# A change to a kernel

A Trainium2 kernel in raw Bass. Each change is traced through the code before it is run; then its result is given, and at the end why.

## The inputs

From the reference program:

~~~python
kernel_name = 'mk_gnn_preln_d1_gnn_r64_00b106'
_drawn_inputs = setup_inputs
def setup_inputs(seed: int=0):
    np.random.seed(seed)
    _w = jnp.asarray
    def _rec_inputs():
        import jax
        import jax.numpy as jnp
        _gk = jax.random.key(seed)
        x = -0.0003713 + 1 * jax.random.normal(jax.random.fold_in(_gk, 1), (100000, 128), jnp.float32)
        src = jax.random.randint(jax.random.fold_in(_gk, 2), (25000,), 0, 100000, jnp.int32)
        dst = jnp.minimum((100000 * jax.random.uniform(jax.random.fold_in(_gk, 3), (25000,)) ** 2.0).astype(jnp.int32), 99999)
        _o = jnp.argsort(dst, stable=True)
        src = src[_o]
        dst = dst[_o]
        return (x, src, dst)
    x, src, dst = _rec_inputs()
    def _L0_gnn_setup():
        import jax, jax.numpy as jnp
        import numpy as np
        N = 100000
        E = 15625
        D_IN = 128
        D_OUT = 128
        key = jax.random.key(seed)
        ks = jax.random.split(key, 6)
        ego_embedding = jax.random.normal(ks[0], (N, D_IN), dtype=jnp.float32)
        norm = jax.random.uniform(ks[1], (N, 1), dtype=jnp.float32)
        src = jax.random.randint(ks[2], (E,), 0, N, dtype=jnp.int32)
        dst = jax.random.randint(ks[3], (E,), 0, N, dtype=jnp.int32)
        s = 1.0 / np.sqrt(D_IN)
        W1 = jax.random.uniform(ks[4], (D_IN, D_OUT), dtype=jnp.float32, minval=-s, maxval=s)
        W2 = jax.random.uniform(ks[5], (D_IN, D_OUT), dtype=jnp.float32, minval=-s, maxval=s)
        return {'ego_embedding': ego_embedding, 'norm': norm, 'src': src, 'dst': dst, 'W1': W1, 'W2': W2}
    _L0_gnn_all = _L0_gnn_setup()
    _L0_gnn_in = {k: v for k, v in _L0_gnn_all.items() if k in ('W1', 'W2')}
    del _L0_gnn_all
    return {'x': x, 'src': src, 'dst': dst, 'L0_gnn_W1': _L0_gnn_in['W1'], 'L0_gnn_W2': _L0_gnn_in['W2']}
def setup_inputs(seed=0):
    import zlib
    import numpy as np
    out = dict(_drawn_inputs(seed))
    spreads = {}
    factors = {'L0_gnn_W2': 3.703}
    for name, (base, spread) in spreads.items():
        noise = np.random.default_rng([zlib.crc32(name.encode()), seed]).standard_normal(out[name].shape)
        drawn = base * np.exp(spread * noise) if base else spread * noise
        out[name] = jnp.asarray(drawn.astype(out[name].dtype))
    for name, factor in factors.items():
        out[name] = (out[name] * factor).astype(out[name].dtype)
    return out
~~~

## The kernel

This version passes the check below. Parts that the changes do not touch are left out, as marked.

~~~python
from contextlib import ExitStack
import numpy as np
import concourse.bass as bass
from concourse import mybir
ALU = mybir.AluOpType
ACT = mybir.ActivationFunctionType
AX = mybir.AxisListType
F32 = mybir.dt.float32
F16 = mybir.dt.float16
BF16 = mybir.dt.bfloat16
I32 = mybir.dt.int32
P = 128
D = 128
EPS = 1e-5
NORM_MIN = 1e-12
SLOPE = 0.2
TD = 16
TE = 4
TS = TD + 2 * TE
NZ = 4
NQ = TD // 4
BUFS = 4
XBUFS = 12
UN = 12
class Step:
    def __init__(self, blk, r):
        self.blk, self.r = blk, r
    def __call__(self, d=0):
        return self.blk * UN + (self.r + d)
    def buf(self, d=0, n=BUFS):
        return (self.r + d) % n
    def dma(self, d=0, per=1, n=BUFS):
        return (self.blk * (UN // n) + ((self.r + d) // n + 1)) * (16 * per)
def gnn_preln_kernel(nc, x, src, dst, W1, W2, out):
# ... lines 35 to 42 left out
    Q = G // 2
    QW = 2 * P
# ... lines 45 to 47 left out
    RW = G
    RL = E - (P - 1) * RW
    assert 0 < RL <= RW and 2 * RW + TE <= 512
    BEYOND = 1 << 17
# ... lines 52 to 55 left out
    srcd = nc.dram_tensor("src_rows", [Q, QW], F32).ap()
# ... lines 57 to 64 left out
    with ExitStack() as ctx:
        def sb(name, shape, dt=F32):
            return ctx.enter_context(nc.sbuf_tensor(name, shape, dt))
        def sem(name):
            return ctx.enter_context(nc.semaphore(name))
        def sems(name, n=BUFS):
            return [sem(f"{name}{i}") for i in range(n)]
        ident = sb("ident", [P, P])
        nident = sb("nident", [P, P])
        w1 = sb("w1", [P, D])
        w2 = sb("w2", [P, D])
        eps = sb("eps", [P, 1])
        ones = sb("ones", [1, 1])
        xin = sb("xin", [P, BUFS, TD * D])
        ybuf = sb("ybuf", [P, BUFS, TD * D])
        xo = sb("xo", [P, 2, TD * D])
        ct = sb("ct", [P, 2, 4 * D])
# ... lines 82 to 85 left out
        first = sb("first", [P, 1])
        ftab = sb("ftab", [P, 2, RW], F16)
        fcar = sb("fcar", [P, 2], F16)
        edge = sb("edge", [P, 2])
        fcarf = sb("fcarf", [P, 1])
        s4 = sb("s4", [P, Q, 2])
# ... lines 92 to 99 left out
        msg = sb("msg", [P, 2, TE * D])
        ye = sb("ye", [P, BUFS, TE * D])
        oe = sb("oe", [P, BUFS, TE, D])
        bst = sb("bst", [P, 2, TS * 3])
        mean = bst[:, :, 1::3]
        m2 = bst[:, :, 2::3]
        guard = sb("guard", [P, BUFS, TD + TE])
        spread = sb("spread", [P, 2, 2 * TE])
        bia = sb("bia", [P, 2, 2 * TE])
        ss = sb("ss", [P, BUFS, TD + TE])
        d2 = sb("d2", [P, TD + 3 * TE])
        dd = sb("dd", [P, TD + 3 * TE])
        rd = sb("rd", [P, 2, TD + 3 * TE])
        junk = sb("junk", [P, TD + TE, D], BF16)
        cjk = sb("cjk", [P, TE, RW], BF16)
        idx = sb("idx", [P, STEPS, 3, 2, 2], I32)
        idl = sb("idl", [P, Q, 2], I32)
        nd = sb("nd", [P, Q, 2])
# ... lines 118 to 123 left out
        endc = sb("endc", [Q, 7])
        flr = sb("flr", [Q, 1])
        fli = sb("fli", [1, 1], I32)
        ucol = sb("ucol", [Q, 1])
        umax = sb("umax", [1, 1])
        ufli = sb("ufli", [1, 1], I32)
        lrow = sb("lrow", [P, 2, 2 * D])
# ... lines 131 to 136 stand in the diff
        fdd = xo[:, 1, 5 * QW + 2 * RW:5 * QW + 3 * RW].bitcast(I32)
        masks = xin[:, 0, :].rearrange("p (k w) -> p k w", k=4)
        crow, crowf, cjunk, cio = (xin[:, 1, k * CW:(k + 1) * CW] for k in range(4))
        cioi = xin[:, 2, 0:CW].bitcast(I32)
        crowi = crow.bitcast(I32)
        place = xin[:, 2, CW:CW + 1].bitcast(I32)
        placek = xin[:, 2, CW + 1:CW + 5]
        tie = xin[:, 2, CW + 5:CW + 9]
        guardi = xin[0:1, 2, CW + 9:CW + 10].bitcast(I32)
        thr, dcf, cacc, rank = (xin[:, 2, 3 * P * 2 + k * G:3 * P * 2 + (k + 1) * G] for k in range(4))
        ecol = xin[:, 3, 0:3 * G].bitcast(I32).rearrange("p (g c) -> p g c", c=3)
        estage = xin[:, 3, 3 * G:3 * G + 6].bitcast(I32).rearrange("p (b c) -> p b c", b=2)
        pt = ctx.enter_context(nc.psum_tensor("pt", [P, 2, 512], F32))
        pu = ctx.enter_context(nc.psum_tensor("pu", [P, 2, 512], F32))
        pe_s = ctx.enter_context(nc.psum_tensor("pe_s", [P, 512], F32))
        pe_d = ctx.enter_context(nc.psum_tensor("pe_d", [P, 512], F32))
        acc = ctx.enter_context(nc.psum_tensor("acc", [P, 512], F32))
        pe_x = ctx.enter_context(nc.psum_tensor("pe_x", [P, 512], F32))
        pe_m = pe_s
        sums = acc[:, 0:BUFS * (TD + TE)].rearrange("p (b t) -> p b t", b=BUFS)
        turned = [pt[:, 0, :], pt[:, 1, :], pu[:, 0, :], pu[:, 1, :], pe_s[:]]
        s_filled = sem("s_filled")
        s_nat = sem("s_nat")
        s_w = sem("s_w")
# ... lines 161 to 166 left out
        s_carryrow = sem("s_carryrow")
        s_late = sem("s_late")
        s_ends = sem("s_ends")
        s_carry = sem("s_carry")
        s_firstc = sem("s_firstc")
        s_firsts = sem("s_firsts")
        s_totalrow = sem("s_totalrow")
        s_totals = sem("s_totals")
        s_natf = sem("s_natf")
        s_turn = sem("s_turn")
        s_idx = sem("s_idx")
        s_nfd = sem("s_nfd")
        s_fd = sem("s_fd")
# ... lines 180 to 185 stand in the diff
        u_begin = sem("u_begin")
        u_iota = sem("u_iota")
        u_pad = sem("u_pad")
        u_cols = sem("u_cols")
        u_guard = sem("u_guard")
        u_row = sem("u_row")
# ... lines 192 to 197 left out
        x_loaded = sems("x_loaded")
        x_loaded2 = sems("x_loaded2_")
# ... lines 200 to 206 left out
        dg_chain = sem("dg_chain")
        dg_done = sem("dg_done")
# ... lines 209 to 213 left out
        bn_done = sem("bn_done")
# ... lines 215 to 224 left out
        t_done = sem("t_done")
        t_evac = sem("t_evac")
        m_done = sem("m_done")
# ... lines 228 to 239 left out
        def steps(eng, do, last):
# ... lines 241 to 245 left out
            for i in range(LOOPS * UN, last + 1):
                do(Step(LOOPS, i - LOOPS * UN), i)
        def has(i, d):
            return i is None or 0 <= i + d < STEPS
        def whole(n):
            return [(0, n // 16 * 16), (n // 16 * 16, n)] if n % 16 else [(0, n)]
        def chunk(t, s, i, d):
            if i is not None and i + d == STEPS - 1:
                return t[(STEPS - 1) * CH:N, :].rearrange("(p t) f -> p (t f)", t=TD), whole(LASTP)
            return t[bass.ds(s(d) * CH, CH), :].rearrange("(p t) f -> p (t f)", t=TD), whole(P)
# ... lines 256 to 259 left out
        def _(sp):
            sp.dma_start(w1[:], W1).then_inc(s_w, 16)
            sp.dma_start(w2[:], W2).then_inc(s_w, 16)
            sp.wait_ge(s_filled, 1)
            flat = lambda t, a, b, q: t[a:b].rearrange("(q w) -> q w", q=q)
            for row, shift in ((0, 0), (2, 1), (3, None)):
                rows_of = flat(src, 0, QF * QW, QF) if shift is None else flat(dst, shift, QF * QW + shift, QF)
                for lo, hi in whole(QF):
                    sp.dma_start(nat[lo:hi, row, :], rows_of[lo:hi]).then_inc(s_nat, 16)
            sp.dma_start(nat[1:QF, 1, :], flat(dst, QW - 1, QF * QW - 1, QF - 1)).then_inc(s_nat, 16)
            sp.dma_start(nat[0:1, 1, 1:QW], flat(dst, 0, QW - 1, 1)).then_inc(s_nat, 16)
            sp.dma_start(nat[QF:Q, 0, 0:QR], flat(dst, QF * QW, E, 1)).then_inc(s_nat, 16)
            sp.dma_start(nat[QF:Q, 1, 0:QR + 1], flat(dst, QF * QW - 1, E, 1)).then_inc(s_nat, 16)
            sp.dma_start(nat[QF:Q, 2, 0:QR - 1], flat(dst, QF * QW + 1, E, 1)).then_inc(s_nat, 16)
            sp.dma_start(nat[QF:Q, 3, 0:QR], flat(src, QF * QW, E, 1)).then_inc(s_nat, 16)
            for a, at in ((0, 0), (1, 1)):
                for lo, hi in ((0, 112), (112, P - 1)):
                    sp.dma_start(fdp[at + lo:at + hi, a, :], flat(dst, lo * RW, hi * RW, hi - lo)).then_inc(s_fd, 16)
            sp.dma_start(fdp[P - 1:P, 0, 0:RL], flat(dst, (P - 1) * RW, E, 1)).then_inc(s_fd, 16)
            sp.dma_start(fdp[0:1, 1, 0:RL], flat(dst, (P - 1) * RW, E, 1)).then_inc(s_fd, 16)
# ... lines 280 to 285 stand in the diff
            def load_srow(s, d):
                sp.dma_start(
                    srow[:, s.buf(d), :],
                    src_flat[bass.ds(s(d) * (TE * P), TE * P)].rearrange("(o w) -> o w", o=1).to_broadcast([P, TE * P]),
                ).then_inc(srow_loaded[s.buf(d)], 16)
            for i in range(3):
                load_srow(Step(0, 0), i)
            sp.wait_ge(s_late, 1)
            sp.dma_start(flagd, fli[:]).then_inc(s_flag, 16)
            def do(s, i):
# ... lines 296 to 306 stand in the diff
                    ).then_inc(same_loaded[s.buf()], 16)
                if has(i, 3):
                    if has(i, -1):
                        sp.wait_ge(ge_done, s())
                    load_srow(s, 3)
                if has(i, -4):
                    sp.wait_ge(f_done, s(-3))
                    dst_rows, parts = chunk(out, s, i, -4)
                    for lo, hi in parts:
                        sp.dma_start(dst_rows[lo:hi], xo[lo:hi, s.buf(-4, 2), :]).then_inc(out_stored[s.buf(-4)], 16)
                    sp.dma_start(lated[bass.ds(s(-4) * (2 * P), 2 * P), :].rearrange("(h p) w -> p h w", h=2),
                                 oe[:, s.buf(-4), :, :].rearrange("p (h t) f -> p h (t f)", h=2)
                                 ).then_inc(late_stored[s.buf(-4)], 16)
            steps(sp, do, STEPS + 3)
            for b in range(BUFS):
                n = len(range(b, STEPS, BUFS))
                sp.wait_ge(out_stored[b], 16 * n + (more(STEPS - 1, 0) if b == (STEPS - 1) % BUFS else 0))
                sp.wait_ge(late_stored[b], 16 * n)
        @block.gpsimd
        def _(pool):
            pool.memset(ident[:], 0.0).then_inc(s_zero, 1)
# ... lines 328 to 330 left out
            pool.affine_select(out=ident[:], in_=ident[:], compare_op=ALU.not_equal, fill=1.0, base=0,
# ... lines 332 to 334 left out
            with pool.If(unsorted > 0):
                pool.wait_ge(u_begin, 1)
                for a, row in enumerate((0, 3)):
# ... lines 338 to 351 left out
                def load_chunk(c):
                    pool.dma_start(crowi, padded[0, bass.ds(c * CW, CW)].rearrange("(o w) -> o w", o=1)
                                   .to_broadcast([P, CW])).then_inc(u_row, 16)
# ... lines 355 to 385 left out
                pool.wait_ge(s_fd, 16 * 6)
# ... lines 387 to 391 left out
            pool.wait_ge(s_idx, 1)
# ... lines 393 to 454 left out
            with pool.If(late > 0):
                def bring(q, b):
                    pool.tensor_copy(lstage[:, b, :], idl[:, bass.ds(q, 1), :].rearrange("p o h -> p (o h)")
                                     ).then_inc(lstaged, 1)
                    pool.dma_start(lrow[:, b, :], lated[bass.ds(q * P, P), :]).then_inc(late_got[b], 16)
                def put(q, b, times, first=False, last=False):
                    pool.wait_ge(late_got[b], times * 16 + 16)
                    if not first:
# ... lines 463 to 466 left out
                    for h in range(2):
                        scatter(lrow[:, b, h * D:(h + 1) * D], lstage[:, b, h:h + 1], late_put)
                bring(0, 0)
                put(0, 0, 0, first=True)
                with pool.Fori(0, Q // 2 - 1) as half:
                    put(half * 2 + 1, 1, half)
                    put(half * 2 + 2, 0, half + 1)
# ... lines 474 to 477 left out
        def _(dve):
            link = [0]
            def chain(ins):
                link[0] += 1
                ins.then_inc(s_ch, 1)
                dve.wait_ge(s_ch, link[0])
            dve.memset(fdp[:, 0, :], BEYOND)
            dve.memset(fdp[:, 1, :], BEYOND)
# ... lines 486 to 492 stand in the diff
            dve.memset(guard[:], NORM_MIN * NORM_MIN)
            dve.memset(d2[:], 1.0)
            dve.memset(spread[:], 1.0 / D)
            dve.wait_ge(s_iota, 1)
            dve.tensor_scalar(ioq, iotai[0:Q, :], 1.0, None, ALU.add)
            chain(dve.tensor_scalar(rowi[:, 1:2], rowi[:, 0:1], 1, None, ALU.logical_shift_right))
            dve.tensor_scalar(lim[:], rowi[:, 1:2], float(CH), float(CH - 1), ALU.mult, ALU.add)
            dve.wait_ge(s_ident, 1)
            dve.tensor_scalar(nident[:], ident[:], -1.0, None, ALU.mult).then_inc(s_const, 1)
            dve.wait_ge(s_nat, 16 * (6 + 3 * len(whole(QF))))
            dve.scalar_tensor_tensor(flf, nat[:, 1, :], 0.0, nat[:, 0, :], ALU.add, ALU.is_gt, accum_out=ucol[:]
                                     ).then_inc(s_unsorted, 1)
            def local(chain):
                dve.tensor_copy(natf[:, 0, :], nat[:, 3, :])
                chain(dve.tensor_copy(df, nat[:, 0, :]))
                dve.tensor_scalar(natf[:, 1, :], df, float(N - 1), None, ALU.min)
                chain(dve.tensor_tensor(nf, nat[:, 0, :], nat[:, 1, :], ALU.is_equal))
                dve.tensor_tensor(nl, nat[:, 0, :], nat[:, 2, :], ALU.is_equal)
                dve.tensor_copy(nf16[:], nf)
                chain(dve.tensor_tensor_scan(cloc, nf, onesq, 0.0, ALU.mult, ALU.add))
                dve.tensor_copy(endc[:, 0:1], cloc[:, QW - 1:QW])
                dve.tensor_copy(endc[:, 2:3], nf[:, 0:1])
                dve.scalar_tensor_tensor(endc[:, 1:2], cloc[:, QW - 1:QW], float(QW), nf[:, 0:1],
                                         ALU.is_equal, ALU.mult)
                chain(dve.tensor_tensor(fsm, cloc, ioq, ALU.is_equal))
                chain(dve.tensor_scalar(flf, df, lim[:, 0:1], None, ALU.is_gt))
                chain(dve.tensor_tensor(natf[:, 7, :], flf, nl, ALU.max))
                chain(dve.scalar_tensor_tensor(natf[:, 3, :], natf[:, 7, :], PAD, df, ALU.mult, ALU.add))
                chain(dve.tensor_scalar(natf[:, 7, :], flf, -1.0, 1.0, ALU.mult, ALU.add))
                chain(dve.tensor_tensor(flf, natf[:, 7, :], nl, ALU.max))
                chain(dve.scalar_tensor_tensor(natf[:, 4, :], flf, PAD, df, ALU.mult, ALU.add))
                chain(dve.tensor_scalar(flf, natf[:, 4, :], float(N), None, ALU.is_lt))
                chain(dve.tensor_reduce(endc[:, 4:5], flf, AX.X, ALU.max))
# ... lines 526 to 532 left out
            with dve.If(unsorted > 0):
# ... lines 534 to 542 left out
                for k in range(4):
                    last = dve.tensor_scalar(placek[:, k:k + 1], place, float(k * P), None, ALU.add)
# ... lines 545 to 549 left out
                uchain(dve.tensor_scalar(thr, dcf, 0.5, None, ALU.add))
                before = ulink[0]
                each = 1 + G + 4 + 2
                with dve.Fori(0, GP // CW) as c:
# ... lines 554 to 558 left out
                    with dve.Fori(0, G) as g:
                        dve.wait_ge(u_ch, c * each + g + (before + 1))
                        dve.tensor_scalar(cjunk, crowf, thr[:, bass.ds(g, 1)], None, ALU.is_lt, ALU.add,
                                          accum_out=cacc[:, bass.ds(g, 1)]).then_inc(u_ch, 1)
                    for k in range(4):
                        dve.wait_ge(u_ch, c * each + (before + 1 + G + k))
                        dve.scalar_tensor_tensor(cjunk, crowf, dcf[:, bass.ds(c * 4 + k, 1)], masks[:, k, :],
                                                 ALU.is_equal, ALU.mult, accum_out=tie[:, k:k + 1]).then_inc(u_ch, 1)
                    dve.wait_ge(u_ch, c * each + (before + 1 + G + 4))
                    dve.tensor_tensor(rank, rank, cacc, ALU.add).then_inc(u_ch, 1)
                    dve.wait_ge(u_ch, c * each + (before + 2 + G + 4))
                    dve.tensor_tensor(rank[:, bass.ds(c * 4, 4)], rank[:, bass.ds(c * 4, 4)], tie, ALU.add
                                      ).then_inc(u_ch, 1)
                dve.wait_ge(u_ch, GP // CW * each + before)
                dve.tensor_scalar(ecol[:, :, 0], rank, 1.0, None, ALU.add).then_inc(u_rank, 1)
                dve.wait_ge(u_rank, 1)
# ... lines 575 to 586 stand in the diff
            chain(dve.tensor_reduce(rows[0:1, 5, 0:1], pe_s[0:1, 3 * P:3 * P + Q], AX.X, ALU.max))
            dve.tensor_copy(fli[:], rows[0:1, 5, 0:1]).then_inc(s_late, 1)
# ... lines 589 to 635 stand in the diff
                if k == 0:
                    dve.wait_ge(lk_done, s(d) * 2 + (half + 1))
                one = dve.tensor_scalar(cjk[:, half * 2 + k, :], pe_x[:, k * RW:(k + 1) * RW],
                                        s4f[:, bass.ds(s(d) * TE + (half * 2 + k), 1)], None,
                                        ALU.is_equal, ALU.add, accum_out=cnt[:, half * 2 + k:half * 2 + k + 1])
                if k == 1:
                    one.then_inc(cnt_done, 1)
            def degrees(s, d):
                dve.wait_ge(cnt_done, s(d) * 2 + 2)
                dve.scalar_tensor_tensor(deg[:], cnt[:], 1.0, pe_x[:, 2 * RW:2 * RW + TE], ALU.max, ALU.add
                                         ).then_inc(dg_chain, 1)
            def norms_of(s, d):
                dve.wait_ge(dg_chain, s(d + 1))
                dve.tensor_tensor(spread[:, s.buf(d, 2), 0:TE], deg[:], ndf[:, bass.ds(s(d) * TE, TE)], ALU.mult
                                  ).then_inc(dg_done, 1)
            def edge_spread(s, d):
                dve.wait_ge(dg_done, s(d + 1))
                dve.wait_ge(edge_bn_done, s(d + 1))
                dve.scalar_tensor_tensor(d2[:, TD + TE:TD + 3 * TE], m2[:, s.buf(d, 2), TD:TS], EPS * D,
                                         spread[:, s.buf(d, 2), :], ALU.add, ALU.mult).then_inc(d2_ready, 1)
            def edge_bias(s, d):
# ... lines 657 to 672 stand in the diff
                b = s.buf(d)
                if first == 0:
                    dve.wait_ge(x_loaded[b], s.dma(d) + more(i, d))
                for t in range(first, last, 2):
                    if t == TD // 2:
                        dve.wait_ge(x_loaded2[b], s.dma(d) + more(i, d))
                    pair = row_pair(s, d, t, xin[:, b, t * D:(t + 2) * D].rearrange("p (r f) -> p f r", r=2))
                if last == TD:
                    pair.then_inc(bn_done, 1)
            def stats_edges(s, d, k):
                e = s.buf(d, XBUFS)
                at = k % 2 * 2
                if k == 0:
                    dve.wait_ge(xs_got[e], s.dma(d, TE, XBUFS))
                if k == 2:
                    dve.wait_ge(xd_got[e], s.dma(d, TE, XBUFS))
                rows_in = (xs, xd)[k // 2]
                pair = row_pair(s, d, TD + 2 * k, rows_in[:, e, at:at + 2, :].rearrange("p r f -> p f r"))
                if k == 3:
                    pair.then_inc(edge_bn_done, 1)
            def stats_guard(s, d):
                dve.wait_ge(bn_done, s(d + 1))
                dve.tensor_scalar(guard[:, s.buf(d), 0:TD], m2[:, s.buf(d, 2), 0:TD], NORM_MIN * NORM_MIN / D,
                                  EPS * NORM_MIN * NORM_MIN, ALU.mult, ALU.add)
            def out_edges(s, first, last):
                b, e = s.buf(-2), s.buf(-2, XBUFS)
                for t in range(first, last):
                    dve.scalar_tensor_tensor(oe[:, b, t, :], ye[:, b, t * D:(t + 1) * D], rd[:, s.buf(0, 2), TD + t:TD + t + 1],
                                             xd[:, e, t, :], ALU.mult, ALU.add)
            def out_dense(s, first, last):
                b = s.buf(-2)
                for t in range(first, last):
                    f = slice(t * D, (t + 1) * D)
                    dve.scalar_tensor_tensor(xo[:, s.buf(-2, 2), f], ybuf[:, b, f], rd[:, s.buf(0, 2), t:t + 1],
                                                   xin[:, b, f], ALU.mult, ALU.add)
            def leaky_quarter(s, q):
                yq = ybuf[:, s.buf(-1), q * 512:(q + 1) * 512]
# ... lines 710 to 720 stand in the diff
            edge_bias(Step(0, 0), 0)
            def do(s, i):
                if has(i, -1):
                    b, h, hp = s.buf(-1), s.buf(-1, 2), s.buf(-2, 2)
                    dve.wait_ge(et_done, s())
                    dve.wait_ge(same_loaded[b], s.dma(-1))
# ... lines 727 to 733 left out
                    dve.tensor_tensor_scan(agg[:, h, :], same[:, b, :], pe_s[:], start, ALU.mult, ALU.add
                                           ).then_inc(scan_done, 1)
                if has(i, -1):
                    dve.wait_ge(u_evac, s() * NQ)
# ... lines 738 to 740 left out
                    dve.tensor_tensor(prod[:, h, :], agg[:, h, :], hdt[:, h, :], ALU.mult).then_inc(prod_done, 1)
                if has(i, 1):
                    stats_edges(s, 1, 0)
                if has(i, 2):
                    count_one(s, 2, 0, 0)
                if has(i, -1):
                    leaky_quarter(s, 1)
                if has(i, 1):
                    stats_edges(s, 1, 1)
                if has(i, 2):
                    count_one(s, 2, 0, 1)
                if has(i, 1):
                    stats_edges(s, 1, 2)
# ... lines 754 to 766 left out
                if has(i, 1) and has(i, -1):
                    dve.wait_ge(t_done, s() * NQ)
# ... lines 769 to 807 left out
                if has(i, 1):
                    stats_guard(s, 1)
                if has(i, -2):
                    out_dense(s, 8, 9)
                if has(i, 2):
                    count_one(s, 2, 1, 0)
                if has(i, -2):
                    out_dense(s, 9, 10)
                if has(i, 2):
                    count_one(s, 2, 1, 1)
                if has(i, -2):
                    out_dense(s, 10, 11)
                if has(i, 2):
                    degrees(s, 2)
                if has(i, -2):
                    out_dense(s, 11, 12)
                if has(i, 2):
                    norms_of(s, 2)
                if has(i, -2):
                    b, f = s.buf(-2), slice((TD - NZ) * D, TD * D)
                    dve.wait_ge(z_done, s(-1))
                    dve.tensor_tensor(xo[:, s.buf(-2, 2), f], ybuf[:, b, f], xin[:, b, f], ALU.add).then_inc(f_done, 1)
                if has(i, -1):
                    mb = msg[:, s.buf(-1, 2), :]
                    dve.wait_ge(msg_done, s())
                    dve.scalar_tensor_tensor(ye[:, s.buf(-1), :], mb, SLOPE, mb, ALU.mult, ALU.max
# ... lines 834 to 836 left out
        def _(act):
            def row_signs(s, d, i=None):
                h = s.buf(d, 2)
                act.wait_ge(srow_loaded[s.buf(d)], s.dma(d))
                if i is None or i + d >= 2:
                    act.wait_ge(lk_done, s(d - 1) * 2)
# ... lines 843 to 859 stand in the diff
                def relu_rows(to, rows, scale, bias):
                    for t in range(TE):
                        last = act.activation(to[:, t, :], rows[:, t, :], ACT.Relu, bias=bias[:, t:t + 1],
                                              scale=scale[:, t:t + 1])
                    return last
                def squares(d, first, last):
                    b = s.buf(d)
                    for t in range(first, last):
                        act.activation(junk[:, t, :], ybuf[:, b, t * D:(t + 1) * D], ACT.Square,
                                       accum_out=sums[:, b, t:t + 1])
                if has(i, -1):
# ... lines 871 to 874 left out
                    act.copy(hdt[:, s.buf(-1, 2), :], pe_d[:]).then_inc(hdt_done, 1)
# ... lines 876 to 881 left out
                if has(i, -2):
                    squares(-2, 13, TD)
# ... lines 884 to 887 left out
                if has(i, 3):
                    row_signs(s, 3, i)
                if has(i, -2):
                    b = s.buf(-2)
                    act.wait_ge(ye_done, s(-1))
                    for t in range(TE):
                        last = act.activation(junk[:, TD + t, :], ye[:, b, t * D:(t + 1) * D], ACT.Square,
                                              accum_out=sums[:, b, TD + t:TD + t + 1])
# ... lines 896 to 909 left out
                act.activation(dd[:], d2[:], ACT.Sqrt).then_inc(dd_ready, 1)
# ... lines 911 to 919 left out
                if has(i, -2):
                    act.wait_ge(rd_ready, s(2))
                    for t in range(TD - NZ, TD):
                        row = ybuf[:, s.buf(-2), t * D:(t + 1) * D]
# ... lines 924 to 938 left out
        def _(pe):
            pe.wait_ge(s_const, 1)
            pe.wait_ge(s_unsorted, 1)
            pe.matmul(pe_x[0:1, 0:Q], ucol[:, 0:1], ident[0:Q, 0:Q], start=True, stop=True).then_inc(s_urow, 1)
            pe.wait_ge(s_endc, 1)
            for a, row in enumerate((0, 1, 3, 4)):
                for h in range(2):
                    last = pe.transpose(turned[a][:, h * P:h * P + Q], natf[:, row, h * P:(h + 1) * P], ident[0:Q, 0:Q])
            last.then_inc(s_turn, 1)
# ... lines 948 to 968 stand in the diff
                    pe.wait_ge(ge_done, s(d + 1))
                    if i is None or i + d > 0:
                        pe.wait_ge(dg_chain, s(d))
                if half or i is None or i + d > 0:
                    pe.wait_ge(cnt_done, s(d) * 2 + half)
                for k in range(2):
                    edges = slice((half * 2 + k) * P, (half * 2 + k + 1) * P)
                    for part in range(2):
                        last = pe.matmul(pe_x[:, k * RW:(k + 1) * RW], ge[:, h, 0, edges], ftab[:, part, :],
                                         start=part == 0, stop=part == 1)
                if half:
                    for k in range(TE):
                        for sign in range(2):
# ... lines 982 to 1002 stand in the diff
                        pe.wait_ge(u_evac, s() * NQ + (q - 1))
                    for t in range(4):
                        f = slice(t * D, (t + 1) * D)
# ... lines 1006 to 1021 stand in the diff
                    pe.wait_ge(prod_done, s())
                    for t in range(TE):
                        f = slice(t * D, (t + 1) * D)
                        pe.matmul(pe_m[:, f], hdt[:, h, f], w1[:], start=True, stop=False)
                        pe.matmul(pe_m[:, f], agg[:, h, f], w1[:], start=False, stop=False)
                        last = pe.matmul(pe_m[:, f], prod[:, h, f], w2[:], start=False, stop=True)
                    last.then_inc(em_done, 1)
                if has(i, 2):
                    lookup(s, 2, 1)
                if has(i, 0):
# ... lines 1032 to 1038 left out
                    for t in range(TE):
                        f = slice(t * D, (t + 1) * D)
                        pe.transpose(pe_s[:, f], hs[:, h, t, :], ident[:])
                        last = pe.transpose(pe_d[:, f], hd[:, h, t, :], ident[:])
# ... lines 1043 to 1057 left out
~~~

## The check

Each version is built for the chip and then run in the instruction-level simulator with its race detector on. The run must end, and the outputs must be finite and agree with the reference within bounds. A version can fail by a data race, a semaphore race, a deadlock, NaN or inf, wrong values, a read of memory that it has not written, or a refusal by the build. The simulator fills memory that was never written with NaN and refuses most reads of bytes that still belong to an earlier tile.

## Change 1, to the kernel above

~~~diff
--- before.py
+++ after.py
@@ -131,6 +131,7 @@
         nat = xo[0:Q, 1, 0:5 * QW].bitcast(I32).rearrange("q (a w) -> q a w", a=5)
         natf = xo[0:Q, 0, :].rearrange("q (a w) -> q a w", a=8)
         df, nf, nl, cloc, fsm, flf, onesq, ioq = (ye[0:Q, k // 2, k % 2 * QW:(k % 2 + 1) * QW] for k in range(8))
+        lsm = df
         rows = ybuf[0:1, 0, 0:9 * P].rearrange("o (r p) -> o r p", r=9)
         iotai = oe[:, 0, :, :].rearrange("p t f -> p (t f)")[:, 0:QW].bitcast(I32)
         fdp = xo[:, 1, 5 * QW:5 * QW + 2 * RW].bitcast(I32).rearrange("p (a w) -> p a w", a=2)
@@ -180,6 +181,8 @@
         s_ftab = sem("s_ftab")
         s_first = sem("s_first")
         s_flag = sem("s_flag")
+        s_s4 = sem("s_s4")
+        s_eps = sem("s_eps")
         s_unsorted = sem("s_unsorted")
         s_urow = sem("s_urow")
         s_uflag = sem("s_uflag")
@@ -280,6 +283,13 @@
             sp.wait_ge(s_endc, 1)
             sp.dma_start(nfd, nf16[:]).then_inc(s_nfd, 16)
             sp.dma_start(srcd, natf[:, 0, :]).then_inc(s_nfd, 16)
+            def load_x(s, i):
+                src_rows, parts = chunk(x, s, i, 0)
+                for half, loaded in enumerate((x_loaded, x_loaded2)):
+                    f = slice(half * TD * D // 2, (half + 1) * TD * D // 2)
+                    for lo, hi in parts:
+                        sp.dma_start(xin[lo:hi, s.buf(), f], src_rows[lo:hi, f]).then_inc(loaded[s.buf()], 16)
+            load_x(Step(0, 0), 0)
             sp.wait_ge(s_nfd, 32)
             same_flat = nfd.rearrange("q w -> (q w)")
             src_flat = srcd.rearrange("q w -> (q w)")
@@ -296,11 +306,8 @@
                 if has(i, 0):
                     if has(i, -4):
                         sp.wait_ge(f_done, s(-3))
-                    src_rows, parts = chunk(x, s, i, 0)
-                    for half, loaded in enumerate((x_loaded, x_loaded2)):
-                        f = slice(half * TD * D // 2, (half + 1) * TD * D // 2)
-                        for lo, hi in parts:
-                            sp.dma_start(xin[lo:hi, s.buf(), f], src_rows[lo:hi, f]).then_inc(loaded[s.buf()], 16)
+                    if i != 0:
+                        load_x(s, i)
                     sp.dma_start(
                         same[:, s.buf(), :],
                         same_flat[bass.ds(s() * (TE * P), TE * P)].rearrange("(o w) -> o w", o=1).to_broadcast([P, TE * P]),
@@ -486,7 +493,7 @@
             dve.memset(nat[:, 0, :], int(PAD))
             dve.memset(nat[:, 1:3, :], -1)
             dve.memset(nat[:, 3, :], 0).then_inc(s_filled, 1)
-            dve.memset(eps[:], EPS)
+            dve.memset(eps[:], EPS).then_inc(s_eps, 1)
             dve.memset(ones[:], 1.0)
             dve.memset(rows, 0.0)
             dve.memset(onesq, 1.0)
@@ -575,12 +582,27 @@
                 dve.wait_ge(u_back, 112)
                 local(lambda ins: uchain(ins, GP // CW * each))
             dve.tensor_copy(endc[:, 3:4], endc[:, 0:1]).then_inc(s_endc, 1)
+            dve.wait_ge(s_fd, 16 * 6)
+            chain(dve.tensor_scalar(fdp[:], fdp[:], BEYOND, None, ALU.min))
+            chain(dve.tensor_copy(first[:], fdp[:, 0, 0:1]))
+            chain(dve.memset(first[0:1, :], -1.0))
+            dve.tensor_scalar(edge[:, 0:1], first[:], -1.0, 0.5, ALU.mult, ALU.add)
+            dve.tensor_scalar(edge[:, 1:2], first[:], -1.0, -0.5, ALU.mult, ALU.add).then_inc(s_first, 1)
+            chain(dve.tensor_scalar(cjk[:, 0, :], fdp[:, 1, :], first[:, 0:1], None, ALU.is_equal, ALU.add, accum_out=fcarf[:]))
             dve.wait_ge(s_turn, 1)
             for a in range(3):
                 for h in range(2):
                     last = dve.tensor_copy(idx[:, :, a, :, h],
                                            turned[a][:, h * P:h * P + Q].rearrange("p (b q) -> p b q", q=2))
             last.then_inc(s_idx, 1)
+            dve.tensor_scalar(fcar[:, 0:1], fcarf[:], 0.5, None, ALU.mult)
+            dve.tensor_scalar(fcar[:, 1:2], fcarf[:], -0.5, None, ALU.mult)
+            chain(dve.tensor_scalar(fdp[0:1, 1, :], fdp[0:1, 1, :], -1, None, ALU.mult))
+            chain(dve.tensor_tensor(fdd, fdp[:, 0, :], fdp[:, 1, :], ALU.subtract))
+            dve.tensor_scalar(fdp[:, 0, :], fdd, 7, None, ALU.logical_shift_right)
+            chain(dve.tensor_scalar(fdp[:, 1, :], fdd, 127, None, ALU.bitwise_and))
+            dve.tensor_scalar(ftab[:, 0, :], fdp[:, 0, :], 16.0, None, ALU.mult)
+            dve.tensor_scalar(ftab[:, 1, :], fdp[:, 1, :], 0.125, None, ALU.mult).then_inc(s_ftab, 1)
             dve.wait_ge(s_ends, 1)
             for k in range(3):
                 dve.tensor_copy(rows[0:1, k, 0:Q], pe_s[0:1, k * P:k * P + Q])
@@ -589,47 +611,18 @@
             chain(dve.tensor_tensor_scan(rows[0:1, 3, 0:Q], rows[0:1, 1, 0:Q], rows[0:1, 0, 0:Q], 0.0,
                                          ALU.mult, ALU.add))
             dve.tensor_tensor(rows[0:1, 4, 1:Q], rows[0:1, 2, 1:Q], rows[0:1, 3, 0:Q - 1], ALU.mult).then_inc(s_carryrow, 1)
+            for h in range(2):
+                dve.tensor_copy(idl[:, :, h], turned[3][:, h * P:h * P + Q])
+                last = dve.tensor_scalar(s4[:, :, h], turned[0][:, h * P:h * P + Q], 0.25, None, ALU.mult)
+            last.then_inc(s_s4, 1)
+            chain(dve.tensor_scalar(lsm, nl, -1.0, 1.0, ALU.mult, ALU.add))
             dve.wait_ge(s_carry, 1)
             chain(dve.tensor_copy(flr[:], pe_d[0:Q, 0:1]))
             chain(dve.scalar_tensor_tensor(natf[:, 7, :], fsm, flr[:, 0:1], cloc, ALU.mult, ALU.add))
-            chain(dve.tensor_scalar(fsm, nl, -1.0, 1.0, ALU.mult, ALU.add))
-            chain(dve.tensor_tensor(flf, fsm, natf[:, 7, :], ALU.mult))
+            chain(dve.tensor_tensor(flf, lsm, natf[:, 7, :], ALU.mult))
             chain(dve.tensor_tensor_scan(cloc[:, ::-1], nl[:, ::-1], flf[:, ::-1], 0.0, ALU.mult, ALU.add))
             dve.tensor_copy(endc[:, 5:6], cloc[:, 0:1])
             dve.tensor_scalar(endc[:, 6:7], cloc[:, 0:1], 0.0, None, ALU.is_equal).then_inc(s_firstc, 1)
-            chain(dve.tensor_scalar(fsm, cloc, 0.0, None, ALU.is_equal))
-            dve.wait_ge(s_firsts, 1)
-            for k in range(2):
-                last = dve.tensor_copy(rows[0:1, 6 + k, 0:Q], pe_s[0:1, k * P:k * P + Q])
-            chain(last)
-            dve.tensor_tensor_scan(rows[0:1, 8, Q - 1::-1], rows[0:1, 7, Q - 1::-1], rows[0:1, 6, Q - 1::-1], 0.0,
-                                   ALU.mult, ALU.add).then_inc(s_totalrow, 1)
-            dve.wait_ge(s_totals, 1)
-            chain(dve.tensor_copy(flr[:], pe_d[0:Q, 0:1]))
-            dve.scalar_tensor_tensor(natf[:, 7, :], fsm, flr[:, 0:1], cloc, ALU.mult, ALU.add
-                                     ).then_inc(s_natf, 1)
-            for h in range(2):
-                dve.tensor_copy(idl[:, :, h], turned[3][:, h * P:h * P + Q])
-                dve.tensor_scalar(s4[:, :, h], turned[0][:, h * P:h * P + Q], 0.25, None, ALU.mult)
-            dve.wait_ge(s_turn, 2)
-            for h in range(2):
-                last = dve.tensor_scalar(nd[:, :, h], turned[4][:, h * P:h * P + Q], 1.0 / D, None, ALU.mult)
-            last.then_inc(s_idx, 1)
-            dve.wait_ge(s_fd, 16 * 6)
-            chain(dve.tensor_scalar(fdp[:], fdp[:], BEYOND, None, ALU.min))
-            chain(dve.tensor_copy(first[:], fdp[:, 0, 0:1]))
-            chain(dve.memset(first[0:1, :], -1.0))
-            dve.tensor_scalar(edge[:, 0:1], first[:], -1.0, 0.5, ALU.mult, ALU.add)
-            dve.tensor_scalar(edge[:, 1:2], first[:], -1.0, -0.5, ALU.mult, ALU.add).then_inc(s_first, 1)
-            chain(dve.tensor_scalar(cjk[:, 0, :], fdp[:, 1, :], first[:, 0:1], None, ALU.is_equal, ALU.add, accum_out=fcarf[:]))
-            dve.tensor_scalar(fcar[:, 0:1], fcarf[:], 0.5, None, ALU.mult)
-            dve.tensor_scalar(fcar[:, 1:2], fcarf[:], -0.5, None, ALU.mult)
-            chain(dve.tensor_scalar(fdp[0:1, 1, :], fdp[0:1, 1, :], -1, None, ALU.mult))
-            chain(dve.tensor_tensor(fdd, fdp[:, 0, :], fdp[:, 1, :], ALU.subtract))
-            dve.tensor_scalar(fdp[:, 0, :], fdd, 7, None, ALU.logical_shift_right)
-            chain(dve.tensor_scalar(fdp[:, 1, :], fdd, 127, None, ALU.bitwise_and))
-            dve.tensor_scalar(ftab[:, 0, :], fdp[:, 0, :], 16.0, None, ALU.mult)
-            dve.tensor_scalar(ftab[:, 1, :], fdp[:, 1, :], 0.125, None, ALU.mult).then_inc(s_ftab, 1)
             ndf = nd[:].rearrange("p q h -> p (q h)")
             s4f = s4[:].rearrange("p q h -> p (q h)")
             def count_one(s, d, half, k):
@@ -657,16 +650,6 @@
                 dve.scalar_tensor_tensor(bia[:, s.buf(d, 2), :], mean[:, s.buf(d, 2), TD:TS], -1.0,
                                          rd[:, s.buf(d - 1, 2), TD + TE:TD + 3 * TE], ALU.mult, ALU.mult
                                          ).then_inc(affine_ready, 1)
-            for half in range(2):
-                for k in range(2):
-                    count_one(Step(0, 0), 0, half, k)
-            degrees(Step(0, 0), 0)
-            norms_of(Step(0, 0), 0)
-            for half in range(2):
-                for k in range(2):
-                    count_one(Step(0, 0), 1, half, k)
-            degrees(Step(0, 0), 1)
-            norms_of(Step(0, 0), 1)
             def row_pair(s, d, at, rows):
                 return dve.bn_stats(bst[:, s.buf(d, 2), at * 3:(at + 2) * 3], rows)
             def stats_dense(s, d, first, last, i=None):
@@ -710,11 +693,42 @@
                 done = dve.scalar_tensor_tensor(yq, yq, SLOPE, yq, ALU.mult, ALU.max)
                 if q == 3:
                     done.then_inc(y_done, 1)
-            stats_dense(Step(0, 0), 0, 0, TD, 0)
-            for k in range(4):
+            for k in range(2):
+                count_one(Step(0, 0), 0, 0, k)
+            stats_dense(Step(0, 0), 0, 0, 4, 0)
+            chain(dve.tensor_scalar(fsm, cloc, 0.0, None, ALU.is_equal))
+            dve.wait_ge(s_firsts, 1)
+            for k in range(2):
+                last = dve.tensor_copy(rows[0:1, 6 + k, 0:Q], pe_s[0:1, k * P:k * P + Q])
+            chain(last)
+            dve.tensor_tensor_scan(rows[0:1, 8, Q - 1::-1], rows[0:1, 7, Q - 1::-1], rows[0:1, 6, Q - 1::-1], 0.0,
+                                   ALU.mult, ALU.add).then_inc(s_totalrow, 1)
+            stats_dense(Step(0, 0), 0, 4, 10, 0)
+            for k in range(2):
+                count_one(Step(0, 0), 0, 1, k)
+            stats_dense(Step(0, 0), 0, 10, TD, 0)
+            degrees(Step(0, 0), 0)
+            dve.wait_ge(s_totals, 1)
+            chain(dve.tensor_copy(flr[:], pe_d[0:Q, 0:1]))
+            dve.scalar_tensor_tensor(natf[:, 7, :], fsm, flr[:, 0:1], cloc, ALU.mult, ALU.add
+                                     ).then_inc(s_natf, 1)
+            for k in range(2):
                 stats_edges(Step(0, 0), 0, k)
+            for k in range(2):
+                count_one(Step(0, 0), 1, 0, k)
+            dve.wait_ge(s_turn, 2)
+            for h in range(2):
+                last = dve.tensor_scalar(nd[:, :, h], turned[4][:, h * P:h * P + Q], 1.0 / D, None, ALU.mult)
+            last.then_inc(s_idx, 1)
+            stats_guard(Step(0, 0), 0)
+            norms_of(Step(0, 0), 0)
+            for k in range(2, 4):
+                stats_edges(Step(0, 0), 0, k)
+            for k in range(2):
+                count_one(Step(0, 0), 1, 1, k)
             edge_spread(Step(0, 0), 0)
-            stats_guard(Step(0, 0), 0)
+            degrees(Step(0, 0), 1)
+            norms_of(Step(0, 0), 1)
             dve.wait_ge(dd_ready, 1)
             dve.reciprocal(rd[:, 1, :], dd[:]).then_inc(rd_ready, 1)
             dve.wait_ge(rd_ready, 1)
@@ -843,17 +857,25 @@
                 for sign in range(2):
                     last = act.activation(ge[:, h, sign, :], srow[:, s.buf(d), :], ACT.Sign, bias=edge[:, sign:sign + 1])
                 last.then_inc(ge_done, 1)
+            def relu_quarter_of(s, i, q):
+                act.wait_ge(t_done, s() * NQ + (q + 1))
+                if q >= 2 or has(i, -1):
+                    act.wait_ge(m_done, s() * NQ + (q - 1))
+                act.activation(ct[:, q % 2, :], pt[:, q % 2, :], ACT.Relu).then_inc(t_evac, 1)
+            act.wait_ge(s_eps, 1)
+            act.activation(junk[:, 0, 0:1], eps[:], ACT.Sqrt)
             act.wait_ge(s_first, 1)
-            for d in range(3):
+            for d in range(2):
                 row_signs(Step(0, 0), d, 0)
+            for q in range(2):
+                relu_quarter_of(Step(0, 0), 0, q)
+            row_signs(Step(0, 0), 2, 0)
             act.wait_ge(d2_ready, 1)
             act.activation(dd[:], d2[:], ACT.Sqrt).then_inc(dd_ready, 1)
             def do(s, i):
                 def relu_quarter(q):
-                    act.wait_ge(t_done, s() * NQ + (q + 1))
-                    if q >= 2 or has(i, -1):
-                        act.wait_ge(m_done, s() * NQ + (q - 1))
-                    act.activation(ct[:, q % 2, :], pt[:, q % 2, :], ACT.Relu).then_inc(t_evac, 1)
+                    if i != 0 or q >= 2:
+                        relu_quarter_of(s, i, q)
                 def copy_quarter(q):
                     act.wait_ge(m_done, s() * NQ + (q + 1))
                     act.copy(ybuf[:, s.buf(), q * 512:(q + 1) * 512], pu[:, q % 2, :]).then_inc(u_evac, 1)
@@ -948,21 +970,6 @@
             for k, c in enumerate((0, 1, 2, 4)):
                 last = pe.matmul(pe_s[0:1, k * P:k * P + Q], endc[:, c:c + 1], ident[0:Q, 0:Q], start=True, stop=True)
             last.then_inc(s_ends, 1)
-            pe.wait_ge(s_carryrow, 1)
-            pe.matmul(pe_d[0:Q, 0:1], rows[0:1, 4, 0:Q], ones[0:1, 0:1], start=True, stop=True).then_inc(s_carry, 1)
-            pe.wait_ge(s_firstc, 1)
-            for k in range(2):
-                last = pe.matmul(pe_s[0:1, k * P:k * P + Q], endc[:, 5 + k:6 + k], ident[0:Q, 0:Q], start=True, stop=True)
-            last.then_inc(s_firsts, 1)
-            pe.wait_ge(s_totalrow, 1)
-            pe.matmul(pe_d[0:Q, 0:1], rows[0:1, 8, 1:Q + 1], ones[0:1, 0:1], start=True, stop=True).then_inc(s_totals, 1)
-            pe.wait_ge(s_natf, 1)
-            for h in range(2):
-                last = pe.transpose(turned[4][:, h * P:h * P + Q], natf[:, 7, h * P:(h + 1) * P], ident[0:Q, 0:Q])
-            last.then_inc(s_turn, 1)
-            pe.wait_ge(s_idx, 2)
-            pe.wait_ge(s_ftab, 1)
-            pe.wait_ge(s_w, 32)
             def lookup(s, d, half, i=None):
                 h = s.buf(d, 2)
                 if half == 0:
@@ -982,21 +989,42 @@
                             last = pe.matmul(pe_x[:, 2 * RW + k:2 * RW + k + 1], ge[:, h, sign, k * P:(k + 1) * P],
                                              fcar[:, sign:sign + 1], start=sign == 0, stop=sign == 1)
                 last.then_inc(lk_done, 1)
-            for d in range(2):
-                for half in range(2):
-                    lookup(Step(0, 0), d, half, 0)
+            def turn_quarter(s, i, q):
+                if q >= 2 or has(i, -1):
+                    pe.wait_ge(t_evac, s() * NQ + (q - 1))
+                for t in range(4):
+                    f = slice(t * D, (t + 1) * D)
+                    col = q * 4 + t
+                    pe.matmul(pt[:, q % 2, f], xin[:, s.buf(), col * D:(col + 1) * D], ident[:],
+                              is_transpose=True, start=True, stop=False)
+                    last = pe.matmul(pt[:, q % 2, f], mean[:, s.buf(0, 2), col:col + 1].to_broadcast([P, D]),
+                                     nident[:], start=False, stop=True)
+                last.then_inc(t_done, 1)
+            pe.wait_ge(s_carryrow, 1)
+            pe.matmul(pe_d[0:Q, 0:1], rows[0:1, 4, 0:Q], ones[0:1, 0:1], start=True, stop=True).then_inc(s_carry, 1)
+            pe.wait_ge(s_ftab, 1)
+            lookup(Step(0, 0), 0, 0, 0)
+            pe.wait_ge(s_firstc, 1)
+            for k in range(2):
+                last = pe.matmul(pe_s[0:1, k * P:k * P + Q], endc[:, 5 + k:6 + k], ident[0:Q, 0:Q], start=True, stop=True)
+            last.then_inc(s_firsts, 1)
+            lookup(Step(0, 0), 0, 1, 0)
+            pe.wait_ge(s_totalrow, 1)
+            pe.matmul(pe_d[0:Q, 0:1], rows[0:1, 8, 1:Q + 1], ones[0:1, 0:1], start=True, stop=True).then_inc(s_totals, 1)
+            pe.wait_ge(s_s4, 1)
+            pe.wait_ge(s_idx, 1)
+            pe.wait_ge(bn_done, 1)
+            turn_quarter(Step(0, 0), 0, 0)
+            lookup(Step(0, 0), 1, 0, 0)
+            pe.wait_ge(s_natf, 1)
+            for h in range(2):
+                last = pe.transpose(turned[4][:, h * P:h * P + Q], natf[:, 7, h * P:(h + 1) * P], ident[0:Q, 0:Q])
+            last.then_inc(s_turn, 1)
+            turn_quarter(Step(0, 0), 0, 1)
+            lookup(Step(0, 0), 1, 1, 0)
+            pe.wait_ge(s_idx, 2)
+            pe.wait_ge(s_w, 32)
             def do(s, i):
-                def turn_quarter(q):
-                    if q >= 2 or has(i, -1):
-                        pe.wait_ge(t_evac, s() * NQ + (q - 1))
-                    for t in range(4):
-                        f = slice(t * D, (t + 1) * D)
-                        col = q * 4 + t
-                        pe.matmul(pt[:, q % 2, f], xin[:, s.buf(), col * D:(col + 1) * D], ident[:],
-                                  is_transpose=True, start=True, stop=False)
-                        last = pe.matmul(pt[:, q % 2, f], mean[:, s.buf(0, 2), col:col + 1].to_broadcast([P, D]),
-                                         nident[:], start=False, stop=True)
-                    last.then_inc(t_done, 1)
                 def mul_quarter(q):
                     pe.wait_ge(t_evac, s() * NQ + (q + 1))
                     if q >= 2 or has(i, -1):
@@ -1006,16 +1034,17 @@
                         last = pe.matmul(pu[:, q % 2, f], ct[:, q % 2, f], w1[:], start=True, stop=True)
                     last.then_inc(m_done, 1)
                 if has(i, 0):
-                    pe.wait_ge(bn_done, s(1))
-                    turn_quarter(0)
-                    turn_quarter(1)
+                    if i != 0:
+                        pe.wait_ge(bn_done, s(1))
+                        turn_quarter(s, i, 0)
+                        turn_quarter(s, i, 1)
                     mul_quarter(0)
                 if has(i, 2):
                     lookup(s, 2, 0)
                 if has(i, 0):
-                    turn_quarter(2)
+                    turn_quarter(s, i, 2)
                     mul_quarter(1)
-                    turn_quarter(3)
+                    turn_quarter(s, i, 3)
                 if has(i, -1):
                     h = s.buf(-1, 2)
                     pe.wait_ge(hdt_done, s())
~~~

### Trace

1. Hunks in order.
- `lsm = df`: a new name for `ye[0:Q, 0, 0:QW]`.
- `s_s4` and `s_eps` are new semaphores.
- SP: `load_x(Step(0, 0), 0)` moves ahead of `sp.wait_ge(s_nfd, 32)` and writes `xin` slot 0; `do` skips it at `i == 0`.
- `eps` memset increments `s_eps`.
- DVE: the `fdp`/`first`/`edge`/`fcar`/`ftab` block moves up. `idl` and `s4` move up with `s_s4`. `lsm` replaces `fsm` for the mask made from `nl`.
- DVE: the startup counts, degrees and norms are removed from their old place and interleaved with `stats_dense`, the first/total chain, the `nd` write and `stats_edges`.
- ACT: a warm-up Sqrt into `junk`, and quarters 0 and 1 of step 0 moved into the preamble.
- PE: lookups, transposes and turn quarters 0 and 1 of step 0 are interleaved (`pe_x`, `pe_s`, `pe_d`, `pt`).

2. Does the early `load_x` overwrite setup data in `xin` slot 0? Only `masks` lives there, inside the DVE `unsorted` block. SP runs `sp.wait_ge(s_endc, 1)` first, and `s_endc` is incremented after that block. The given `dst` is sorted, so that block is idle anyway. At run-time trips `i` is None, so `i != 0` holds and loads continue; slot 0 is loaded once for step 0. Closed by the `s_endc` wait.

3. Is `lsm` safe on `df`'s bytes? The last printed reads of `df` are in `local`, for `natf[:, 4, :]`, under `chain`. The write of `lsm` is chained, and its reader `chain(dve.tensor_tensor(flf, lsm, natf[:, 7, :], ALU.mult))` comes later. Step 0 writes to `ye` are far off. `fsm` now stays intact until `chain(dve.tensor_scalar(fsm, cloc, 0.0, ...))`, past its reader in the first `natf[:, 7, :]` write.

4. The moved `fdp` block. Sizes: E = 25000, QW = 256, so Q = 98, G = RW = 196; `fdd` ends at 1280 + 588 = 1868, below 2048. `dve.wait_ge(s_fd, 16 * 6)` travels with it. `fcarf` is chained before `fcar`; `fdd` is chained before its two readers; the chain on `fdp[:, 1, :]` is a later DVE instruction than the write of `fdp[:, 0, :]`, so both are finished before `ftab`. PE reads `ftab` and `fcar` after `pe.wait_ge(s_ftab, 1)`.

5. PSUM `pt` bank 0 holds `turned[0]`, read for `idx` and now `s4`. PE does `pe.wait_ge(s_s4, 1)` and `pe.wait_ge(s_idx, 1)` before `turn_quarter(Step(0, 0), 0, 0)`. Bank 1 holds `turned[1]`, whose reads also end before `s_idx`. `turned[3]` is `pu` bank 1; its `idl` reads precede the `s_s4` increment. `pe_s`: the s_firsts matmuls follow `s_firstc`, after DVE's copies; the later transposes follow `s_natf`, after DVE's `rows` copies. Main-loop writes to `pe_s` follow `pe.wait_ge(s_idx, 2)`. No bank is shared out of order in the printed lines.

6. Deadlock, run by hand.
- PE lookup (0, half 0) needs `ge_done` 1. ACT gives that after `s_eps`, `s_first` and `srow_loaded`. `lk_done` = 1.
- DVE `count_one(0, 0, k)` brings `cnt_done` to 1, then `stats_dense` 0..4, then waits `s_firsts`. PE supplies it after `s_firstc`.
- PE lookup (0, half 1) needs `cnt_done` 1: `lk_done` = 2. DVE's half 1 gives `cnt_done` 2; rows 10..16 give `bn_done` 1; `degrees` gives `dg_chain` 1.
- PE supplies `s_totals`, turns quarter 0, and looks up (1, half 0) with `ge_done` 2, `dg_chain` 1, `cnt_done` 2: `lk_done` = 3.
- DVE gives `s_natf` before it needs `lk_done` 3, and counts to `cnt_done` 3. PE gives `s_turn` 2, turns quarter 1, and looks up (1, half 1): `lk_done` = 4. DVE reaches `cnt_done` 4.
- ACT `relu_quarter_of` needs `t_done` 1 and 2, then `row_signs` d=2 needs `lk_done` 2. All arrive.

The `xs_got` waits depend on Pool lines that are left out; the printed Pool wait is `s_idx` 1, which DVE gives early. No cycle is visible.

7. `stats_dense` split 0–4, 4–10, 10–16: the `x_loaded` wait occurs at `first == 0`, the `x_loaded2` wait at t = 8 inside the second call, and `bn_done` at `last == TD`. Even starts keep the pairs aligned. Counts stay right.

8. Same-engine reads on DVE. `s4` is written, then `chain(lsm...)` and later chains wait for a later DVE instruction before `count_one` reads `s4f`. That one is ordered.

Is `nd` ordered in the same way? The new lines are:
`last = dve.tensor_scalar(nd[:, :, h], turned[4]..., 1.0 / D, None, ALU.mult)`
`last.then_inc(s_idx, 1)`
`stats_guard(Step(0, 0), 0)`
`norms_of(Step(0, 0), 0)`
`norms_of` reads `ndf[:, bass.ds(0, TE)]`, columns q = 0, 1, both h, as `in1` of a `tensor_tensor`. Both `nd` writes touch those bytes.

Waits between: `stats_guard` has `dve.wait_ge(bn_done, 1)`, reached by the pair that ended `stats_dense(…, 10, TD)`, before `nd`. `norms_of` has `dve.wait_ge(dg_chain, 1)`, reached by `degrees(Step(0, 0), 0)`, also before `nd`. Neither can hold until `nd` is written. DVE never waits for `s_idx`; only PE and Pool do. No `chain` falls between.

Before the change, `nd` was followed by the `s_fd` block with its chains, so a wait covered it. Moving that block up, and `degrees(Step(0, 0), 0)` ahead of the `nd` writes, removed the covering waits.

9. Does the queue itself order the pair? The Trainium skill, on the vector engine's DRAIN, states that program order does not make a same-engine read-after-write safe and that a semaphore is one remedy; it also says one intervening DVE instruction removed the measured staleness. `stats_guard` puts one such instruction between, so real values may well come out right. The checker looks for order, though. The kernel's own steady code waits even across interposed work: `degrees(s, 2)`, then `out_dense(s, 11, 12)`, then `norms_of` with its `dg_chain` wait. An unordered access pair on `nd` remains.

10. Remaining places. `degrees(…, 1)` overwrites `deg` after `edge_spread` waited `dg_done` 1, so `norms_of(0)` has read it. `cnt` is rewritten after `lk_done` 3, which PE gave after `dg_chain` 1. `dve.wait_ge(rd_ready, 1)` covers `rd`. The warm-up Sqrt reads `eps` after `s_eps` and writes one bf16 element of `junk`; legal operands.

11. Weighing: deadlock, PSUM reuse, bounds and counts close. The certain finding is the read of `nd` by the first `norms_of` with only already-met waits after the write, present on every schedule. The forecast is a data race reported at that read during startup, before any output. The residual doubt is whether the detector accepts the intervening `stats_guard` instruction.

Verdict before the run: it fails with a data race (chance of passing: 14 in 100).

### Result

The version failed with a data race.

~~~text
RaceCondition: Single-core race (core 0)
READ(nd) without proper synchronization with prior op WRITE(nd) which is DVE instruction #101, but this READ is only synchronized with DVE instructions through #96.
Prior Instruction I-2396 : DVE TensorScalarPtr wait:S[s_turn]>=2 out=[dt.float32@nd_set:[[196, 128], [2, 98]]] in=[dt.float32@pe_s_set:[[512, 128], [1, 98]], 0.0078125] op0=AluOpType.mult reverse0=False op1=AluOpType.bypass reverse1=False apply_transpose=False is_tensor_scalar_addr=False is_scalar_tensor_tensor=False is_tensor_tensor_scan=False negate_second_output=False 
Current Instruction I-2401 : DVE TensorTensor wait:S[dg_chain]>=1 out=[dt.float32@spread_set:[[16, 128], [1, 4]]] in=[dt.float32@deg_set:[[4, 128], [1, 4]], dt.float32@nd_set:[[196, 128], [1, 4]]] op=AluOpType.mult  update:S[dg_done]++1
~~~

## Trying a fix

Trace step 8 found this fault: DVE write #101 of `nd` (I-2396) is read by I-2401, whose met `dg_chain` wait leaves it synchronized only through #96. The repair can supply a DVE wait on the write's own increment; `s_idx` at 2 is that count.

~~~diff
--- before.py
+++ after.py
@@ -722,4 +722,5 @@
             last.then_inc(s_idx, 1)
             stats_guard(Step(0, 0), 0)
+            dve.wait_ge(s_idx, 2)
             norms_of(Step(0, 0), 0)
             for k in range(2, 4):
~~~

The second `s_idx` increment sits on the last `nd` write, so the wait orders both halves before either `norms_of`. No engine has to act between that increment and the wait, so it adds no deadlock, and no count changes. The remaining risk is a second fault hidden behind this race, most likely in the interleaved startup or against left-out Pool lines. The other printed DVE pairs in the moved code appear covered, which favours a pass. Chance of passing: 85 in 100.

The patched version passed the check.

The run confirms that the added wait removes the race and that no further fault shows in the simulator; the patched version was not run on a chip. It cures the fault and gives up no part of the change: `stats_guard` still runs ahead of the wait. "the write's own increment" is false of #101, since `s_idx` rides on the h = 1 write. The order through #96 comes by `s_turn`, not `dg_chain`.

## Why change 1 failed

The message reports the unordered pair, and the Trainium skill (VectorE: DVE Perf Modes) gives the rule: DVE program order does not make a same-engine read-after-write safe. Before the change, the `chain` calls of the `fdp`/`first` block stood between the pair, each waiting for a later DVE instruction. The page also measured that one intervening DVE instruction removes the staleness, so a chip would likely read correctly, though this was not run.

The trace in hindsight. Step 8 decided it and holds: it listed the waits between the `nd` writes and `norms_of` and found none that needed an increment made at or after the writes. Step 11's doubt, whether the detector accepts the intervening `stats_guard` instruction, is settled: it does not. The pass of the patched version supports, in the simulator, the closures of steps 3 to 7 and 10. Step 6 rested on left-out Pool lines for `xs_got`, as it said.

To carry over. When a block of chained DVE instructions is moved away, check each remaining write-then-read pair on DVE for an explicit drain or for a wait that can be met only once an increment on the write itself or on a later DVE compute instruction (not on a nop) has been made; a wait already met earlier, or an unrelated DVE instruction in between, does not satisfy the race detector.
